# A change to a kernel

A Trainium2 kernel in raw Bass. Each change is traced through the code before it is run; then its result is given, and at the end why.

## The inputs

From the reference program:

~~~python
kernel_name = 'mk_early_fusion_d1_tok_img1024_r4_e7c503'
~~~

The reference program's inputs, by name, type and shape:

~~~text
x: float32 [32, 3, 224, 224]
txt: float32 [32, 128, 256]
L0_tok_W: float32 [256, 588]
L0_tok_b: float32 [256]
L0_attn_scale1: float32 [256]
L0_attn_scale2: float32 [256]
L0_attn_gamma: float32 [256]
L0_attn_qkv_w: float32 [768, 256]
L0_attn_proj_w: float32 [256, 256]
L0_attn_proj_b: float32 [256]
L0_attn_conv1_w: float32 [512, 256]
L0_attn_conv1_b: float32 [512]
L0_attn_conv2_w: float32 [256, 512]
L0_attn_conv2_b: float32 [256]
L0_ffn_W_fc: float32 [1024, 256]
L0_ffn_ln_w: float32 [1024]
L0_ffn_ln_b: float32 [1024]
L0_ffn_W_proj: float32 [256, 1024]
~~~

## The kernel

This version passes the check below. Parts that the changes do not touch are left out, as marked.

~~~python
import numpy as np
from contextlib import ExitStack
import concourse.bass as bass
from concourse import mybir
P = 128
BATCHES = 32
GRID, PATCH, CHANNELS = 16, 14, 3
PATCHES = GRID * GRID
PIXELS = CHANNELS * PATCH * PATCH
TEXT = 128
TOKENS = PATCHES + TEXT
TILES = TOKENS // P
IMAGE_TILES = PATCHES // P
DIM = 256
GROUPS = DIM // P
HEADS, HEAD = 16, 16
GROUP_HEADS = P // HEAD
HIDDEN = 512
HIDDEN_TILES = HIDDEN // P
WIDE = 1024
WIDE_TILES = WIDE // P
PAIRS = WIDE_TILES // 2
FULL = PIXELS // P
REST = PIXELS - FULL * P
LN_EPS = 1e-5
RMS_EPS = 1e-6
WEIGHT_SCALE = 64.0
KV_SCALE = 1.0 / 64
Q_SCALE = 16384.0
OUT_SCALE = 8.0
GELU_SCALE = 16.0
ATTN_SCALE = OUT_SCALE * WEIGHT_SCALE
MLP_SCALE = GELU_SCALE * WEIGHT_SCALE
SQUARE_SCALE = 1.0 / 16
RMS_FACTOR = (DIM ** 0.5 + RMS_EPS) / DIM ** 0.5
DEN_EPS = 1e-6 * Q_SCALE * KV_SCALE
FIRST_LOOPED, LAST_LOOPED = 6, 29
def build(nc, image, text, tok_w, tok_b, columns, rows, qkv_w, proj_w, conv1_w, conv2_w, fc_w,
          ffn_w, out):
    fp32, fp16, bf16 = mybir.dt.float32, mybir.dt.float16, mybir.dt.bfloat16
    ALU, ACT, AX = mybir.AluOpType, mybir.ActivationFunctionType, mybir.AxisListType
    out_v = out.rearrange("b (t p) e -> b p t e", p=P)
    ctx = ExitStack()
    with ctx:
        def sb(name, shape, dt=fp32):
            return ctx.enter_context(nc.sbuf_tensor(name, shape, dt))
        def sem(name):
            return ctx.enter_context(nc.semaphore(name))
# ... lines 49 to 51 left out
        conv1_hi, conv1_lo = (sb(f"conv1_{s}", [P, GROUPS, HIDDEN], fp16) for s in ("hi", "lo"))
        conv2_hi, conv2_lo = (sb(f"conv2_{s}", [P, HIDDEN_TILES, DIM], fp16) for s in ("hi", "lo"))
        fc_q = sb("fc_q", [P, GROUPS, WIDE], fp16)
        ffn_q = sb("ffn_q", [P, WIDE_TILES, DIM], fp16)
        attn_bias = sb("attn_bias", [P, DIM], bf16)
# ... lines 57 to 65 left out
        cols_all = sb("cols_all", [P, columns.shape[1]])
        scale1_cols, scale2_cols = cols_all[:, 0:GROUPS], cols_all[:, GROUPS:2 * GROUPS]
        conv1_bias = cols_all[:, 2 * GROUPS:2 * GROUPS + HIDDEN_TILES]
        ln_b_cols, ln_w_cols = (cols_all[:, 2 * GROUPS + HIDDEN_TILES + n * WIDE_TILES:][:, 0:WIDE_TILES]
                                for n in range(2))
        rows_all = sb("rows_all", [P, 3 * DIM])
        gamma_all, proj_b_all, conv2_b_all = (rows_all[:, n * DIM:(n + 1) * DIM] for n in range(3))
        tok_raw = sb("tok_raw", [P, FULL + 1, DIM])
        proj_raw = sb("proj_raw", [P, GROUPS, DIM])
        bias_rest = sb("bias_rest", [P, DIM])
# ... lines 76 to 79 left out
        threshold = sb("threshold", [P, 2, 3])
# ... lines 81 to 138 left out
        RAW = GROUPS * WIDE
        fc_raw, ffn_raw = g_flat[:, 0:RAW], g_square_flat[:, 0:RAW]
        conv1_raw = g_flat[:, RAW:RAW + GROUPS * HIDDEN].rearrange("p (n f) -> p n f", n=GROUPS)
        conv2_raw = g_square_flat[:, RAW:RAW + HIDDEN_TILES * DIM].rearrange("p (n f) -> p n f", n=HIDDEN_TILES)
        ffn_q32 = ffn_raw.rearrange("p (n f) -> p n f", n=WIDE_TILES)
        unread_abs = below = [x[:, 0:RAW] for x in (gw_hi_flat, gw_lo_flat)]
        hid_flat = hid[:, :, :].rearrange("p n f -> p (n f)")
        qkv_raw = hid_flat.rearrange("p (n f) -> p n f", n=GROUPS)
        ln_b_wide, ln_w_wide = (fc_raw[:, n * WIDE:(n + 1) * WIDE].rearrange("p (n f) -> p n f", n=WIDE_TILES)
                                for n in range(2))
        BANK = 512
        A, B, C, D = (ctx.enter_context(nc.psum_tensor(f"pair_{s}", [P, 2 * BANK], fp32)) for s in "ABCD")
        def by_token(pair):
            return pair[:, 0:TILES * DIM].rearrange("p (t e) -> p t e", t=TILES)
        def by_channel(pair):
            return pair[:, :].rearrange("p (g n) -> p g n", g=2)[:, :, 0:TOKENS]
# ... lines 155 to 161 left out
        ND = P + GROUP_HEADS
        read_ps = D[:, :].rearrange("p (g n) -> p g n", g=2)[:, :, 0:TILES * ND].rearrange(
            "p g (t n) -> p g t n", t=TILES)
        tok_ps = C[:, 0:BANK].rearrange("p (t e) -> p t e", t=IMAGE_TILES)
        readT_ps, aT_ps = by_channel(D), by_channel(B)
        attn_ps = by_token(A)
        ffn_ps = [C[:, BANK:BANK + DIM], C[:, 0:DIM], D[:, 0:DIM]]
        sums_ps = A[:, TOKENS:TOKENS + 2 * TILES]
        (tok_loaded, columns_loaded, qkv_loaded, rows_loaded, proj_loaded, conv1_loaded, conv2_loaded,
         fc_loaded, ffn_loaded) = (sem(f"{s}_loaded") for s in (
             "tok", "columns", "qkv", "rows", "proj", "conv1", "conv2", "fc", "ffn"))
        setup_done = sem("setup_done")
        ones_row_set = sem("ones_row_set")
        setup_chain = sem("setup_chain")
        pool_chain = sem("pool_chain")
        tok_ready, qkv_ready, ternary_ready, shift_ready = (
            sem(f"{s}_ready") for s in ("tok", "qkv", "ternary", "shift"))
        absolute_summed = sem("absolute_summed")
        wide_ready = sem("wide_ready")
        compared = sem("compared")
        pe_absolute, pe_shift = sem("pe_absolute"), sem("pe_shift")
        pixels_loaded = [sem(f"pixels_loaded{p}") for p in range(2)]
        text_loaded = [sem(f"text_loaded{p}") for p in range(2)]
        stored = [sem(f"stored{p}") for p in range(2)]
        (pe_kv01, pe_kv2, pe_xT, pe_q, pe_hT, pe_hid01, pe_hid23, pe_kv, pe_mlp, pe_read, pe_tok,
         pe_readT, pe_attn) = (sem(f"pe_{s}") for s in (
             "kv01", "kv2", "xT", "q", "hT", "hid01", "hid23", "kv", "mlp", "read", "tok",
             "readT", "attn"))
        pe_aT, act_aT, dve_aT = ([sem(f"{s}_aT{c}") for c in range(GROUPS)] for s in ("pe", "act", "dve"))
        pe_g = [sem(f"pe_g{j}") for j in range(PAIRS)]
        pe_ffn = [sem(f"pe_ffn{t}") for t in range(TILES)]
        pe_sums = sem("pe_sums")
        (act_k01, act_k2, act_k, act_xT, act_q_square, act_q, act_hT, act_hid01, act_hid23, act_h,
         act_readT, act_squares1, act_pixels) = (sem(f"act_{s}") for s in (
             "k01", "k2", "k", "xT", "q_square", "q", "hT", "hid01", "hid23", "h", "readT",
             "squares1", "pixels"))
        act_product = [sem(f"act_product{t}") for t in range(TILES)]
        act_exp_table = sem("act_exp_table")
        act_g, act_g_square = ([sem(f"act_{s}{j}") for j in range(PAIRS)] for s in ("g", "g_square"))
        (dve_v01, dve_v2, dve_xT, dve_q_hi, dve_q, dve_hT, dve_hid01_hi, dve_hid01, dve_hid23_hi,
# ... lines 202 to 218 left out
        def reached(engine, semaphore, count):
            if not isinstance(count, int) or count > 0:
                engine.wait_ge(semaphore, count)
        class Step:
            def __init__(self, pair, parity):
                self.looped = not isinstance(pair, int)
                step = 2 * pair + parity
                self.parity = parity
                self.embed, self.attn, self.mlp, self.ffn, self.finish, self.fetch = (
                    step + d if self.looped or 0 <= step + d < BATCHES else None
                    for d in (1, 0, -1, -2, -3, 2))
                if self.looped:
                    self.pair = pair
                else:
                    self.pair = step // 2
        def run(engine, body, ahead=None):
            for step in range(-1, FIRST_LOOPED):
                if ahead and step in ahead:
                    ahead[step]()
                body(Step(step // 2, step % 2))
            with engine.Fori(FIRST_LOOPED // 2, (LAST_LOOPED + 1) // 2) as pair:
                for parity in range(2):
                    body(Step(pair, parity))
            for step in range(LAST_LOOPED + 1, BATCHES + 3):
                body(Step(step // 2, step % 2))
        block = ctx.enter_context(nc.Block())
        @block.sync
        def _(sp):
            def fetch_pixels(parity, b):
                sp.dma_start(pixels[parity][:, 0:FULL, :],
                             image[b, 0:FULL * P, :].rearrange("(n p) f -> p n f", p=P)
                             ).then_inc(pixels_loaded[parity], 16)
                sp.dma_start(pixels[parity][0:REST, FULL, :],
                             image[b, FULL * P:PIXELS, :]).then_inc(pixels_loaded[parity], 16)
            sp.dma_start(pixels[0][:, 0:FULL, :], image[0, 0:FULL * P, :].rearrange("(n p) f -> p n f", p=P)
                         ).then_inc(pixels_loaded[0], 16)
            sp.wait_ge(ones_row_set, 1)
            sp.dma_start(pixels[0][0:REST, FULL, :], image[0, FULL * P:PIXELS, :]).then_inc(pixels_loaded[0], 16)
            sp.dma_start(tok_raw[:, 0:FULL, :], tok_w[0:FULL * P, :].rearrange("(n p) f -> p n f", p=P)
                         ).then_inc(tok_loaded, 16)
            sp.dma_start(tok_raw[0:REST, FULL, :], tok_w[FULL * P:PIXELS, :]).then_inc(tok_loaded, 16)
            sp.dma_start(tok_raw[REST:REST + 1, FULL, :], tok_b[None, :]).then_inc(tok_loaded, 16)
            sp.dma_start(fc_raw.rearrange("p (n f) -> p n f", n=GROUPS),
                         fc_w.rearrange("(n p) f -> p n f", p=P)).then_inc(fc_loaded, 16)
            sp.dma_start(ffn_raw.rearrange("p (n f) -> p n f", n=WIDE_TILES),
                         ffn_w.rearrange("(n p) f -> p n f", p=P)).then_inc(ffn_loaded, 16)
            fetch_pixels(1, 1)
            def body(s):
                if s.embed is not None:
                    p = 1 - s.parity
                    reached(sp, dve_hx, s.embed - 1)
                    sp.dma_start(h[p][:, IMAGE_TILES, :], text[s.embed, :, :]).then_inc(text_loaded[p], 16)
                if s.fetch is not None and not (isinstance(s.fetch, int) and s.fetch < 2):
                    reached(sp, act_pixels, s.fetch - 1)
                    reached(sp, dve_pixels, s.fetch - 1)
                    fetch_pixels(s.parity, s.fetch)
                if s.finish is not None:
                    p = 1 - s.parity
                    reached(sp, dve_result, s.finish + 1)
                    sp.dma_start(out_v[s.finish, :, :, :], result[p][:, :, :]).then_inc(stored[p], 16)
            run(sp, body)
            for p in range(2):
                sp.wait_ge(stored[p], 16 * (BATCHES // 2))
        @block.gpsimd
        def _(pool):
            G = nc.gpsimd
# ... lines 285 to 303 left out
            G.tensor_copy(block_mask[:, :, :], head_mask[:, :, None].to_broadcast([P, GROUP_HEADS, HEAD])
                          ).then_inc(setup_done, 1)
            def power(dst, src, n, done):
                return G.tensor_tensor(dst, src, minus_half[:, 0:n], ALU.pow).then_inc(done, 1)
            def body(s):
                def add_pair(src, part, done, ready, j):
                    b = s.ffn
                    reached(pool, ready[j], b + 1)
                    if j == 1:
                        reached(pool, ready[0], b + 1)
                        first = src[:, 0:2, :]
                    else:
                        reached(pool, done[j - 1], b + 1)
                        first = part[:, :, :]
                    G.tensor_tensor(part[:, :, :], first, src[:, 2 * j:2 * j + 2, :], ALU.add).then_inc(done[j], 1)
                def add_halves(part, total, parts_done, done):
                    b = s.ffn
                    reached(pool, parts_done[PAIRS - 1], b + 1)
                    G.tensor_tensor(total[:, :], part[:, 0, :], part[:, 1, :], ALU.add).then_inc(done, 1)
                def low_total(n):
                    b = s.ffn
                    reached(pool, act_total_hi[n], b + 1)
                    G.tensor_tensor(total_lo[:, n, :], (g_total, square_total)[n][:, :], total_hi[:, n, :],
                                    ALU.subtract).then_inc(pool_total[n], 1)
                def add_g(j):
                    if j == 1:
                        reached(pool, pool_g_total, s.ffn)
                    add_pair(g, g_part, pool_g_part, act_g, j)
                def add_square(j):
                    if j == 1:
                        reached(pool, pool_square_total, s.ffn)
                    add_pair(g_square, square_part, pool_square_part, act_g_square, j)
# ... lines 336 to 348 left out
                if s.mlp is not None:
                    b = s.mlp
                    reached(pool, dve_mv2, b + 1)
                    G.tensor_tensor(var2[:, :], mv2[:, :, 1], eps[:, 0:TILES], ALU.add).then_inc(pool_var2, 1)
                    reached(pool, pool_var2, b + 1)
                    reached(pool, dve_hn, b)
# ... lines 355 to 360 left out
                if s.embed is not None:
# ... lines 362 to 364 left out
                    power(rstd1[:, 0:TILES], mv1[:, :, 1], TILES, pool_rstd1)
                    G.tensor_tensor(var1[:, :], mv1[:, :, 1], eps[:, 0:TILES], ALU.add).then_inc(pool_var1, 1)
                    reached(pool, pool_var1, b + 1)
                    power(rstd1[:, TILES:2 * TILES], var1[:, :], TILES, pool_rstd1_eps)
# ... lines 369 to 390 left out
                if s.mlp is not None:
# ... lines 392 to 396 left out
                    G.tensor_tensor(h2s[1 - s.parity][:, :, :], h2[:, :, :],
                                    ln_shift[:, None, :].to_broadcast([P, TILES, DIM]), ALU.add).then_inc(pool_h2s, 1)
                if s.attn is not None:
                    b = s.attn
                    reached(pool, dve_hx, b + 1)
                    reached(pool, dve_h2, b)
                    G.tensor_tensor(hxb[:, :, :], hx[:, :, :], mlp_bias[:, None, :].to_broadcast([P, TILES, DIM]),
                                    ALU.add).then_inc(pool_hxb, 1)
            links = [3]
            def link(ins):
                links[0] += 1
                ins.then_inc(pool_chain, 1)
                pool.wait_ge(pool_chain, links[0])
            def biases():
                pool.wait_ge(rows_loaded, 16)
                G.tensor_tensor(mlp_bias[:, :], conv2_b_all, gamma_all, ALU.mult)
                link(G.tensor_tensor(bias_rest[:, :], proj_b_all, gamma_all, ALU.mult))
                link(G.tensor_tensor(bias_rest[:, :], bias_rest[:, :], attn_scale[:, 0:1].to_broadcast([P, DIM]), ALU.mult))
                for part in range(3):
                    at = slice(32 * part, 32 * part + 1)
                    link(G.tensor_copy(attn_bias[at, :], bias_rest[at, :]))
                    if part < 2:
                        link(G.tensor_copy(bias_part[:, :], bias_rest[:, :]))
                        link(G.tensor_tensor(bias_rest[:, :], bias_rest[:, :], bias_part[:, :], ALU.subtract))
            def ternary_weights():
                for which, dst in enumerate((fc_q, ffn_q)):
                    flat = dst[:, :, :].rearrange("p n f -> p (n f)")
                    pool.wait_ge(compared, which + 1)
                    last = G.tensor_tensor(flat, flat, below[which], ALU.subtract)
                last.then_inc(ternary_ready, 1)
            def ahead_of_attention():
                biases()
                ternary_weights()
            run(pool, body, {0: ahead_of_attention})
        @block.vector
        def _(dve):
            V = nc.vector
            links = [0]
            def link(ins):
                links[0] += 1
                ins.then_inc(setup_chain, 1)
                dve.wait_ge(setup_chain, links[0])
            def split(hi, lo, src):
                link(V.tensor_copy(hi, src))
                link(V.tensor_tensor(lo, src, hi, ALU.subtract))
            def split_scaled(hi, lo, raw, scale_cols):
                for i in range(GROUPS):
                    last = V.tensor_scalar(hi[:, i, :], raw[:, i, :], scale_cols[:, i:i + 1], None, ALU.mult)
                link(last)
                for i in range(GROUPS):
                    last = V.scalar_tensor_tensor(lo[:, i, :], raw[:, i, :], scale_cols[:, i:i + 1], hi[:, i, :],
                                                  ALU.mult, ALU.subtract)
                link(last)
            V.memset(pixels[0][64:P, FULL, :], 1.0)
            V.memset(pixels[1][64:P, FULL, :], 1.0)
            V.memset(tok_raw[64:P, FULL, :], 1.0).then_inc(ones_row_set, 1)
            def embedding_weights():
                split_pixels(0, 0)
                dve.wait_ge(tok_loaded, 16 * 3)
                link(V.tensor_scalar(tok_hi[:, :, :], tok_raw[:, :, :], WEIGHT_SCALE, None, ALU.mult))
                link(V.scalar_tensor_tensor(tok_lo[:, :, :], tok_raw[:, :, :], WEIGHT_SCALE, tok_hi[:, :, :],
                                            ALU.mult, ALU.subtract))
                V.memset(spacer[:, :], 0.0).then_inc(tok_ready, 1)
                dve.wait_ge(columns_loaded, 16)
                link(V.tensor_scalar(cols_all[:, 0:2 * GROUPS], cols_all[:, 0:2 * GROUPS], RMS_FACTOR * WEIGHT_SCALE,
                                     None, ALU.mult))
                dve.wait_ge(qkv_loaded, 16)
                split_scaled(qkv_hi, qkv_lo, qkv_raw, scale1_cols)
                V.tensor_copy(spacer[:, :], qkv_lo[:, 0, 0:1]).then_inc(qkv_ready, 1)
            def attention_weights():
                dve.wait_ge(setup_done, 1)
                dve.wait_ge(rows_loaded, 16)
                dve.wait_ge(proj_loaded, 16)
                for i in range(GROUPS):
                    last = V.scalar_tensor_tensor(proj_raw[:, i, :], proj_raw[:, i, :], WEIGHT_SCALE,
                                                  gamma_all, ALU.mult, ALU.mult)
                link(last)
                split(proj_hi[:, :, :], proj_lo[:, :, :], proj_raw[:, :, :])
                dve.wait_ge(pe_absolute, 1)
                link(V.tensor_scalar(threshold[:, :, 0], D[:, 0:2], 1.0 / (WIDE * DIM), 1e-6, ALU.mult, ALU.add))
                V.tensor_scalar(threshold[:, :, 1], threshold[:, :, 0], 0.5, None, ALU.mult)
                link(V.tensor_scalar(threshold[:, :, 2], threshold[:, :, 0], -0.5, None, ALU.mult))
                for which, (raw, above) in enumerate(((fc_raw, fc_q), (ffn_raw, ffn_q))):
                    V.tensor_scalar(below[which], raw, threshold[:, which, 2:3], None, ALU.is_lt)
                    V.tensor_scalar(above[:, :, :].rearrange("p n f -> p (n f)"), raw, threshold[:, which, 1:2], None,
                                    ALU.is_gt).then_inc(compared, 1)
            def mlp_weights():
                dve.wait_ge(conv1_loaded, 16)
                dve.wait_ge(conv2_loaded, 16)
                split_scaled(conv1_hi, conv1_lo, conv1_raw, scale2_cols)
                for i in range(HIDDEN_TILES):
                    last = V.scalar_tensor_tensor(conv2_raw[:, i, :], conv2_raw[:, i, :], WEIGHT_SCALE, gamma_all,
                                                  ALU.mult, ALU.mult)
                link(last)
                split(conv2_hi[:, :, :], conv2_lo[:, :, :], conv2_raw)
            def shift():
                dve.wait_ge(pe_shift, 1)
                V.tensor_copy(ln_weight_sum[:, :], D[:, DIM:2 * DIM])
                V.tensor_copy(ln_shift[:, :], D[:, 0:DIM]).then_inc(shift_ready, 1)
            def ternary_for_bias():
                dve.wait_ge(ternary_ready, 1)
                V.tensor_copy(ffn_q32, ffn_q[:, :, :])
                V.tensor_copy(ln_w_wide, ln_w_cols[:, :, None].to_broadcast([P, WIDE_TILES, P]))
                V.tensor_copy(ln_b_wide, ln_b_cols[:, :, None].to_broadcast([P, WIDE_TILES, P])
                              ).then_inc(wide_ready, 1)
            def split_pixels(b, p):
                reached(dve, act_pixels, b + 1)
                reached(dve, pe_tok, b)
                V.tensor_tensor(pixels_lo[:, :, :], pixels[p][:, :, :], pixels_hi[:, :, :],
                                ALU.subtract).then_inc(dve_pixels, 1)
            def body(s):
                def low(dst, ps, hi, b, ready, war, war_count, done):
                    reached(dve, ready, b + 1)
                    reached(dve, war, war_count)
                    V.tensor_tensor(dst, ps, hi, ALU.subtract).then_inc(done, 1)
                def split_g(j):
                    b = s.ffn
                    reached(dve, act_g[j], b + 1)
                    reached(dve, pe_ffn[TILES - 1], b)
                    for n in (2 * j, 2 * j + 1):
                        last = V.tensor_scalar(gw_hi[:, n, :], g[:, n, :], ln_w_cols[:, n:n + 1], None, ALU.mult)
                    last.then_inc(dve_gw_hi[j], 1)
                    reached(dve, dve_gw_hi[j], b + 1)
                    for n in (2 * j, 2 * j + 1):
                        last = V.scalar_tensor_tensor(gw_lo[:, n, :], g[:, n, :], ln_w_cols[:, n:n + 1], gw_hi[:, n, :],
                                                      ALU.mult, ALU.subtract)
                    last.then_inc(dve_gw[j], 1)
                def means():
                    b = s.finish
                    reached(dve, pe_sums, b + 1)
                    reached(dve, pool_g_var, b)
                    reached(dve, dve_centred, b)
                    V.tensor_scalar(g_mean[:, :], sums_ps[:, 0:TILES], 1.0 / WIDE, None, ALU.mult)
                    V.tensor_scalar(g_minus_mean[:, :], sums_ps[:, 0:TILES], -1.0 / WIDE, None, ALU.mult)
                    V.tensor_scalar(g_square_mean[:, :], sums_ps[:, TILES:2 * TILES], 1.0 / (WIDE * SQUARE_SCALE ** 2), LN_EPS,
                                    ALU.mult, ALU.add).then_inc(dve_g_means, 1)
                def finish():
                    b, p = s.finish, 1 - s.parity
# ... lines 535 to 547 left out
                    for t in range(TILES):
                        last = V.scalar_tensor_tensor(result[p][:, t, :], result[p][:, t, :], g_rstd[:, t:t + 1],
                                                      h2s[p][:, t, :], ALU.mult, ALU.add)
                    last.then_inc(dve_result, 1)
                if s.attn is not None:
# ... lines 553 to 555 left out
                    V.tensor_scalar(v[:, 0:2, :, 0:P].rearrange("p t g n -> p (t g) n"),
                                    kv01_ps[:, :, DIM:2 * DIM].rearrange("p t (g n) -> p t g n", g=GROUPS),
                                    1.0 / WEIGHT_SCALE, None, ALU.mult).then_inc(dve_v01, 1)
                    reached(dve, act_k2, b + 1)
                    V.tensor_scalar(v[:, 2, :, 0:P], kv2_ps[:, DIM:2 * DIM].rearrange("p (g n) -> p g n", g=GROUPS),
                                    1.0 / WEIGHT_SCALE, None, ALU.mult).then_inc(dve_v2, 1)
                if s.mlp is not None:
                    low(xT_lo[:, :, :], xT_ps, xT_hi[:, :, :], s.mlp, act_xT, pe_hid23, s.mlp, dve_xT)
                if s.ffn is not None:
                    low(hT_lo[:, :, :], hT_ps, hT_hi[:, :, :], s.ffn, act_hT, pe_g[PAIRS - 1], s.ffn, dve_hT)
                if s.finish is not None and s.attn is not None:
                    means()
                    finish()
# ... lines 569 to 576 left out
                if s.mlp is not None:
                    b = s.mlp
                    for at, ready, hi_done, done in ((0, act_hid01, dve_hid01_hi, dve_hid01),
                                                     (2, act_hid23, dve_hid23_hi, dve_hid23)):
                        reached(dve, ready, b + 1)
# ... lines 582 to 585 left out
                        V.scalar_tensor_tensor(hid_lo[:, at:at + 2, :], hid[:, at:at + 2, :], GELU_SCALE,
                                               hid_hi[:, at:at + 2, :], ALU.mult, ALU.subtract).then_inc(done, 1)
                if s.attn is not None:
                    b = s.attn
# ... lines 590 to 611 left out
                if s.mlp is not None:
# ... lines 613 to 616 left out
                    V.scalar_tensor_tensor(h2[:, :, :], mlp_ps, 1.0 / MLP_SCALE, hxb[:, :, :], ALU.mult,
                                           ALU.add).then_inc(dve_h2, 1)
                    reached(dve, dve_h2, b + 1)
                    for t in range(TILES):
# ... lines 621 to 627 left out
                if s.attn is not None:
                    b = s.attn
                    reached(dve, pe_read, b + 1)
                    V.tensor_scalar(den[:, :, :, :], read_ps[:, :, :, P:ND], DEN_EPS, 1.0 / OUT_SCALE,
                                    ALU.add, ALU.mult).then_inc(dve_den, 1)
                    reached(dve, dve_den, b + 1)
                    V.reciprocal(z[:, :, :, :], den[:, :, :, :]).then_inc(dve_z, 1)
                    reached(dve, dve_z, b + 1)
                    reached(dve, pe_readT, b)
                    for n in range(GROUPS):
                        last = V.tensor_tensor(
                            read[:, :, n * P:(n + 1) * P].rearrange("p t (a c) -> p t a c", c=HEAD),
                            read_ps[:, n, :, 0:P].rearrange("p t (a c) -> p t a c", c=HEAD),
                            z[:, n, :, :][:, :, :, None].to_broadcast([P, TILES, GROUP_HEADS, HEAD]), ALU.mult)
                    last.then_inc(dve_read, 1)
                    if not s.looped and b == 0:
                        ternary_for_bias()
                if s.ffn is not None:
                    split_g(2)
                    split_g(3)
                if s.embed is not None:
                    b, p = s.embed, 1 - s.parity
                    reached(dve, act_h, b + 1)
                    dve.wait_ge(text_loaded[p], 16 * (s.pair + 1 if s.parity == 0 else s.pair + 2))
                    for t in range(TILES):
                        last = V.bn_stats(stats1[:, t, :], h[p][:, t, :])
# ... lines 654 to 684 left out
                if s.attn is not None:
# ... lines 686 to 688 left out
                    V.scalar_tensor_tensor(hx[:, :, :], x1[:, :, :], 1.0 / ATTN_SCALE, h[p][:, :, :], ALU.mult,
                                           ALU.add).then_inc(dve_hx, 1)
                if s.mlp is not None:
                    b = s.mlp
# ... lines 693 to 699 left out
                    b = s.attn
                    reached(dve, pool_rms, b + 1)
                    reached(dve, pe_xT, b)
                    for t in range(TILES):
                        last = V.tensor_scalar(xn[:, t, :], x1[:, t, :], rms[:, t:t + 1], DIM ** 0.5, ALU.mult, ALU.mult)
                    last.then_inc(dve_xn, 1)
            run(dve, body, {-1: embedding_weights, 0: attention_weights, 1: mlp_weights, 2: shift})
        @block.scalar
        def _(act):
            S = nc.scalar
            act.wait_ge(setup_done, 1)
            S.activation(unread_exp[:, :], eps[:, 0:1], ACT.Exp).then_inc(act_exp_table, 1)
            act.wait_ge(pixels_loaded[0], 32)
            act.dma_start(cols_all[:, :], columns).then_inc(columns_loaded, 16)
            act.dma_start(qkv_raw[:, :, :], qkv_w.rearrange("(n p) f -> p n f", p=P)).then_inc(qkv_loaded, 16)
            act.dma_start(rows_all[:, :], rows.to_broadcast([P, 3 * DIM])).then_inc(rows_loaded, 16)
            act.dma_start(proj_raw[:, :, :], proj_w.rearrange("(n p) f -> p n f", p=P)).then_inc(proj_loaded, 16)
            act.dma_start(conv1_raw, conv1_w.rearrange("(n p) f -> p n f", p=P)).then_inc(conv1_loaded, 16)
            act.dma_start(conv2_raw, conv2_w.rearrange("(n p) f -> p n f", p=P)).then_inc(conv2_loaded, 16)
            def high_pixels(b, p, loaded):
                act.wait_ge(pixels_loaded[p], 32 * loaded)
                reached(act, pe_tok, b)
                S.activation(pixels_hi[:, :, :], pixels[p][:, :, :], ACT.Copy).then_inc(act_pixels, 1)
            def absolute_sums():
                act.wait_ge(fc_loaded, 16)
                act.wait_ge(ffn_loaded, 16)
                for n, raw in enumerate((fc_raw, ffn_raw)):
                    last = S.activation(unread_abs[n], raw, ACT.Abs, accum_out=absolute_sum[:, n:n + 1])
                last.then_inc(absolute_summed, 1)
                act.wait_ge(columns_loaded, 16)
            def body(s):
                def high(dst, ps, b, ready, war, war_count, done):
                    reached(act, ready, b + 1)
                    reached(act, war, war_count)
                    S.activation(dst, ps, ACT.Copy).then_inc(done, 1)
                def gelu(j):
                    b = s.ffn
                    reached(act, pe_g[j], b + 1)
                    reached(act, dve_gw[j], b)
                    reached(act, act_g_square[j], b)
                    reached(act, pool_g_part[max(j, 1)], b)
                    S.activation(g[:, 2 * j:2 * j + 2, :], g_ps[j], ACT.Gelu).then_inc(act_g[j], 1)
                def high_total(n):
                    b = s.ffn
                    reached(act, (pool_g_total, pool_square_total)[n], b + 1)
                    reached(act, pe_sums, b)
                    S.activation(total_hi[:, n, :], (g_total, square_total)[n][:, :], ACT.Copy
                                 ).then_inc(act_total_hi[n], 1)
                def take_product(t):
                    b = s.ffn
                    reached(act, pe_ffn[t], b + 1)
                    reached(act, dve_centred, b)
                    S.activation(product[:, t, :], ffn_ps[t], ACT.Copy).then_inc(act_product[t], 1)
                def square(j):
                    b = s.ffn
                    reached(act, act_g[j], b + 1)
                    reached(act, pool_square_part[max(j, 1)], b)
                    S.activation(g_square[:, 2 * j:2 * j + 2, :], g[:, 2 * j:2 * j + 2, :],
                                 ACT.Square, scale=SQUARE_SCALE).then_inc(act_g_square[j], 1)
# ... lines 759 to 814 left out
                if s.embed is not None:
                    for c in range(GROUPS):
                        high(aT_hi[:, c, :], aT_ps[:, c, :], s.embed, pe_aT[c], pe_q, s.embed, act_aT[c])
                if s.attn is not None:
                    b = s.attn
# ... lines 820 to 824 left out
                if s.ffn is not None:
                    take_product(2)
                    high_total(0)
                if s.embed is not None:
                    reached(act, act_exp_table, s.embed + 1)
                    S.activation(unread_exp[:, :], eps[:, 0:1], ACT.Exp).then_inc(act_exp_table, 1)
                if s.ffn is not None:
                    high_total(1)
            def ahead_of_embedding():
                high_pixels(0, 0, 1)
                absolute_sums()
            run(act, body, {-1: ahead_of_embedding})
        @block.tensor
        def _(pe):
            T = nc.tensor
            def ahead_of_embedding():
                pe.wait_ge(tok_ready, 1)
            def ahead_of_attention():
                pe.wait_ge(setup_done, 1)
                pe.wait_ge(absolute_summed, 1)
                T.matmul(D[:, 0:2], ones_f[:, :], absolute_sum[:, :], start=True, stop=True).then_inc(pe_absolute, 1)
                pe.wait_ge(qkv_ready, 1)
            def ahead_of_ffn():
                pe.wait_ge(wide_ready, 1)
                pe.wait_ge(dve_readT, 2)
                for n in range(WIDE_TILES):
                    last = T.matmul(D[:, 0:DIM], ln_b_wide[:, n, :], ffn_q32[:, n, :], start=n == 0,
                                    stop=n == WIDE_TILES - 1)
                for n in range(WIDE_TILES):
                    last = T.matmul(D[:, DIM:2 * DIM], ln_w_wide[:, n, :], ffn_q32[:, n, :], start=n == 0,
                                    stop=n == WIDE_TILES - 1)
                last.then_inc(pe_shift, 1)
            def three(dst, pairs, bias=None):
                products = []
                for (s_hi, s_lo), (m_hi, m_lo) in pairs:
                    products += [(s_hi, m_hi), (s_hi, m_lo), (s_lo, m_hi)]
                if bias is not None:
                    products.append((ones_bf[:, :], bias))
                for n, (stationary, mov) in enumerate(products):
                    last = T.matmul(dst, stationary, mov, start=n == 0, stop=n == len(products) - 1)
                return last
            def tile(x, c, t):
                return x[:, c, t * P:(t + 1) * P]
            def turn(ps, src, groups_done=None):
                for c in range(GROUPS):
                    for t in range(TILES):
                        last = T.transpose(ps[:, c, t * P:(t + 1) * P], src[:, t, c * P:(c + 1) * P], identity[:, :])
                    if groups_done:
                        last.then_inc(groups_done[c], 1)
                return last
            def body(s):
                def keys_values(t, ps):
                    return three(ps, [((tile(aT_hi, c, t), tile(aT_lo, c, t)),
                                             (qkv_hi[:, c, DIM:], qkv_lo[:, c, DIM:])) for c in range(GROUPS)])
                def wide(j):
                    for half in range(2):
                        w = slice((2 * j + half) * P, (2 * j + half + 1) * P)
                        n = 0
                        for c in range(GROUPS):
                            for part in (hT_hi, hT_lo):
                                last = T.matmul(g_ps[j][:, half, :], fc_q[:, c, w], part[:, c, :], start=n == 0, stop=n == 3)
                                n += 1
                    last.then_inc(pe_g[j], 1)
                def narrow(t):
                    n = 0
                    for w in range(WIDE_TILES):
                        if t == 0 and w % 2 == 0:
                            reached(pe, dve_gw[w // 2], s.ffn + 1)
                        for part in (gw_hi, gw_lo):
                            last = T.matmul(ffn_ps[t], tile(part, w, t), ffn_q[:, w, :], start=n == 0,
                                            stop=n == 2 * WIDE_TILES - 1)
                            n += 1
                    last.then_inc(pe_ffn[t], 1)
                def sums():
                    for n in range(2):
                        reached(pe, pool_total[n], s.finish + 1)
                        for t in range(TILES):
                            at = n * TILES + t
                            for part in (total_hi, total_lo):
                                last = T.matmul(sums_ps[:, at:at + 1], tile(part, n, t), ones_16[:, 0:1],
                                                start=part is total_hi, stop=part is total_lo)
                    last.then_inc(pe_sums, 1)
# ... lines 907 to 978 left out
                        reached(pe, dve_g_means, s.finish + 1)
                    for n in range(GROUPS):
                        for t in range(TILES):
                            last = T.matmul(kv_ps[:, n, :], k[:, t, n * P:(n + 1) * P], v[:, t, n, :],
                                            start=t == 0, stop=t == TILES - 1)
                    last.then_inc(pe_kv, 1)
                if s.ffn is not None:
                    if s.mlp is not None:
                        reached(pe, act_hid01, s.mlp + 1)
                    wide(1)
                if s.mlp is not None:
                    b = s.mlp
                    reached(pe, dve_hid01, b + 1)
# ... lines 992 to 997 left out
                if s.ffn is not None:
                    if s.attn is not None:
                        reached(pe, dve_kv, s.attn + 1)
                    elif s.finish is not None:
                        reached(pe, dve_g_means, s.finish + 1)
                    wide(2)
                if s.attn is not None:
                    b = s.attn
                    reached(pe, dve_kv, b + 1)
                    reached(pe, dve_q, b + 1)
                    if s.ffn is not None:
                        reached(pe, act_g[0], s.ffn + 1)
                    for t in range(TILES):
                        for n in range(GROUPS):
                            last = three(read_ps[:, n, t, :],
                                         [((tile(q_hi, n, t), tile(q_lo, n, t)), (kv_hi[:, n, :], kv_lo[:, n, :]))])
                    last.then_inc(pe_read, 1)
                if s.ffn is not None:
                    reached(pe, act_g[1], s.ffn + 1)
                    wide(3)
                if s.embed is not None:
                    b, p = s.embed, 1 - s.parity
                    reached(pe, dve_pixels, b + 1)
                    if s.mlp is not None:
                        reached(pe, dve_h2, s.mlp + 1)
                    elif s.attn is not None:
                        reached(pe, act_q_square, s.attn + 1)
                    for t in range(IMAGE_TILES):
                        last = three(tok_ps[:, t, :],
                                     [tuple(tuple(x[0:P if n < FULL else REST + 1, n, cut] for x in pair)
# ... lines 1028 to 1035 left out
                if s.ffn is not None:
                    if s.mlp is not None:
                        reached(pe, dve_h2, s.mlp + 1)
                    narrow(0)
                    if s.embed is not None:
                        reached(pe, act_h, s.embed + 1)
                    narrow(1)
                if s.attn is not None:
                    b = s.attn
                    reached(pe, dve_readT, b + 1)
                    if s.ffn is not None:
                        reached(pe, act_g[2], s.ffn + 1)
                    for t in range(TILES):
                        last = three(attn_ps[:, t, :],
                                     [((tile(readT_hi, c, t), tile(readT_lo, c, t)), (proj_hi[:, c, :], proj_lo[:, c, :]))
                                      for c in range(GROUPS)], bias=attn_bias[:, :])
                    last.then_inc(pe_attn, 1)
                if s.embed is not None:
                    b, p = s.embed, 1 - s.parity
                    reached(pe, dve_a, b + 1)
                    if s.ffn is not None:
                        reached(pe, act_g[3], s.ffn + 1)
                    elif s.mlp is not None:
                        reached(pe, act_hid01, s.mlp + 1)
                    turn(aT_ps, a[p], pe_aT)
# ... lines 1061 to 1065 left out
_INS = ["image", "text", "tok_w", "tok_b", "columns", "rows", "qkv_w", "proj_w", "conv1_w", "conv2_w",
        "fc_w", "ffn_w"]
def kernel(x, txt, L0_tok_W, L0_tok_b, L0_attn_scale1, L0_attn_scale2, L0_attn_gamma, L0_attn_qkv_w,
# ... lines 1069 to 1074 left out
    columns = np.concatenate([np.asarray(c).reshape(-1, P).T for c in (
        L0_attn_scale1, L0_attn_scale2, L0_attn_conv1_b, L0_ffn_ln_b, L0_ffn_ln_w)], axis=1)
    rows = np.concatenate([np.asarray(r)[None] for r in (
        L0_attn_gamma, L0_attn_proj_b, L0_attn_conv2_b)], axis=1)
# ... lines 1079 to 1083 left out
    for name, array in zip(_INS, given):
        array = np.ascontiguousarray(array)
        arrays[f"in_{name}"] = array
        args.append(nc.dram_tensor(f"in_{name}", array.shape, mybir.dt.from_np(array.dtype),
                                   kind="ExternalInput").ap())
    out = nc.dram_tensor("out", (BATCHES, TOKENS, DIM), mybir.dt.float32, kind="ExternalOutput").ap()
# ... lines 1090 to 1093 left out
~~~

## The check

Each version is built for the chip and then run in the instruction-level simulator with its race detector on. The run must end, and the outputs must be finite and agree with the reference within bounds. A version can fail by a data race, a semaphore race, a deadlock, NaN or inf, wrong values, a read of memory that it has not written, or a refusal by the build. The simulator fills memory that was never written with NaN and refuses most reads of bytes that still belong to an earlier tile. The race detector takes semaphore waits and drains, with what follows from them, as order. Queue order serves between TensorE's matmuls and transposes, except in the row-tile case below; on another engine it does not order a compute instruction's write after an earlier compute instruction's read, whatever the distance. It also counts as data races, when nothing orders them, two engines on one PSUM bank and 32-partition quadrant, reads included; two matmuls from different row tiles of one tiling mode into one bank and quadrant; and two Pool instructions in which different Q7 cores both read or both write the same 16 partitions, the cores being counted from each operand's start partition. A wait on an engine's compute instruction covers its earlier compute instructions. Most reads of SBUF or PSUM bytes last written under another tensor's name are refused, padding included.

## Change 1, to the kernel above

~~~diff
--- before.py
+++ after.py
@@ -178,6 +178,8 @@
             sem(f"{s}_ready") for s in ("tok", "qkv", "ternary", "shift"))
         absolute_summed = sem("absolute_summed")
         wide_ready = sem("wide_ready")
+        bias_ready = sem("bias_ready")
+        absolute_taken = sem("absolute_taken")
         compared = sem("compared")
         pe_absolute, pe_shift = sem("pe_absolute"), sem("pe_shift")
         pixels_loaded = [sem(f"pixels_loaded{p}") for p in range(2)]
@@ -244,6 +246,8 @@
         block = ctx.enter_context(nc.Block())
         @block.sync
         def _(sp):
+            def by_row(w):
+                return w.rearrange("(n p) f -> p n f", p=P)
             def fetch_pixels(parity, b):
                 sp.dma_start(pixels[parity][:, 0:FULL, :],
                              image[b, 0:FULL * P, :].rearrange("(n p) f -> p n f", p=P)
@@ -258,13 +262,19 @@
                          ).then_inc(tok_loaded, 16)
             sp.dma_start(tok_raw[0:REST, FULL, :], tok_w[FULL * P:PIXELS, :]).then_inc(tok_loaded, 16)
             sp.dma_start(tok_raw[REST:REST + 1, FULL, :], tok_b[None, :]).then_inc(tok_loaded, 16)
-            sp.dma_start(fc_raw.rearrange("p (n f) -> p n f", n=GROUPS),
-                         fc_w.rearrange("(n p) f -> p n f", p=P)).then_inc(fc_loaded, 16)
-            sp.dma_start(ffn_raw.rearrange("p (n f) -> p n f", n=WIDE_TILES),
-                         ffn_w.rearrange("(n p) f -> p n f", p=P)).then_inc(ffn_loaded, 16)
+            for dst, src, loaded in ((cols_all[:, :], columns, columns_loaded), (qkv_raw, by_row(qkv_w), qkv_loaded),
+                                     (h[0][:, IMAGE_TILES, :], text[0, :, :], text_loaded[0]),
+                                     (conv1_raw, by_row(conv1_w), conv1_loaded),
+                                     (rows_all[:, :], rows.to_broadcast([P, 3 * DIM]), rows_loaded),
+                                     (proj_raw[:, :, :], by_row(proj_w), proj_loaded)):
+                sp.dma_start(dst, src).then_inc(loaded, 16)
             fetch_pixels(1, 1)
+            for dst, src, loaded in ((conv2_raw, by_row(conv2_w), conv2_loaded),
+                                     (fc_raw.rearrange("p (n f) -> p n f", n=GROUPS), by_row(fc_w), fc_loaded),
+                                     (ffn_q32, by_row(ffn_w), ffn_loaded)):
+                sp.dma_start(dst, src).then_inc(loaded, 16)
             def body(s):
-                if s.embed is not None:
+                if s.embed is not None and (s.looped or s.embed > 0):
                     p = 1 - s.parity
                     reached(sp, dve_hx, s.embed - 1)
                     sp.dma_start(h[p][:, IMAGE_TILES, :], text[s.embed, :, :]).then_inc(text_loaded[p], 16)
@@ -414,7 +424,7 @@
                 link(G.tensor_tensor(bias_rest[:, :], bias_rest[:, :], attn_scale[:, 0:1].to_broadcast([P, DIM]), ALU.mult))
                 for part in range(3):
                     at = slice(32 * part, 32 * part + 1)
-                    link(G.tensor_copy(attn_bias[at, :], bias_rest[at, :]))
+                    G.tensor_copy(attn_bias[at, :], bias_rest[at, :]).then_inc(bias_ready, 1)
                     if part < 2:
                         link(G.tensor_copy(bias_part[:, :], bias_rest[:, :]))
                         link(G.tensor_tensor(bias_rest[:, :], bias_rest[:, :], bias_part[:, :], ALU.subtract))
@@ -450,6 +460,12 @@
             V.memset(pixels[0][64:P, FULL, :], 1.0)
             V.memset(pixels[1][64:P, FULL, :], 1.0)
             V.memset(tok_raw[64:P, FULL, :], 1.0).then_inc(ones_row_set, 1)
+            def ternary_for_bias():
+                dve.wait_ge(ternary_ready, 1)
+                V.tensor_copy(ffn_q32, ffn_q[:, :, :])
+                V.tensor_copy(ln_w_wide, ln_w_cols[:, :, None].to_broadcast([P, WIDE_TILES, P]))
+                V.tensor_copy(ln_b_wide, ln_b_cols[:, :, None].to_broadcast([P, WIDE_TILES, P])
+                              ).then_inc(wide_ready, 1)
             def embedding_weights():
                 split_pixels(0, 0)
                 dve.wait_ge(tok_loaded, 16 * 3)
@@ -463,6 +479,7 @@
                 dve.wait_ge(qkv_loaded, 16)
                 split_scaled(qkv_hi, qkv_lo, qkv_raw, scale1_cols)
                 V.tensor_copy(spacer[:, :], qkv_lo[:, 0, 0:1]).then_inc(qkv_ready, 1)
+                conv1_weights()
             def attention_weights():
                 dve.wait_ge(setup_done, 1)
                 dve.wait_ge(rows_loaded, 16)
@@ -472,18 +489,23 @@
                                                   gamma_all, ALU.mult, ALU.mult)
                 link(last)
                 split(proj_hi[:, :, :], proj_lo[:, :, :], proj_raw[:, :, :])
+            def mean_absolute():
                 dve.wait_ge(pe_absolute, 1)
-                link(V.tensor_scalar(threshold[:, :, 0], D[:, 0:2], 1.0 / (WIDE * DIM), 1e-6, ALU.mult, ALU.add))
+                V.tensor_scalar(threshold[:, :, 0], D[:, 0:2], 1.0 / (WIDE * DIM), 1e-6, ALU.mult, ALU.add
+                                ).then_inc(absolute_taken, 1)
+            def compare_ternary():
+                dve.wait_ge(absolute_taken, 1)
                 V.tensor_scalar(threshold[:, :, 1], threshold[:, :, 0], 0.5, None, ALU.mult)
                 link(V.tensor_scalar(threshold[:, :, 2], threshold[:, :, 0], -0.5, None, ALU.mult))
                 for which, (raw, above) in enumerate(((fc_raw, fc_q), (ffn_raw, ffn_q))):
                     V.tensor_scalar(below[which], raw, threshold[:, which, 2:3], None, ALU.is_lt)
                     V.tensor_scalar(above[:, :, :].rearrange("p n f -> p (n f)"), raw, threshold[:, which, 1:2], None,
                                     ALU.is_gt).then_inc(compared, 1)
-            def mlp_weights():
+            def conv1_weights():
                 dve.wait_ge(conv1_loaded, 16)
+                split_scaled(conv1_hi, conv1_lo, conv1_raw, scale2_cols)
+            def conv2_weights():
                 dve.wait_ge(conv2_loaded, 16)
-                split_scaled(conv1_hi, conv1_lo, conv1_raw, scale2_cols)
                 for i in range(HIDDEN_TILES):
                     last = V.scalar_tensor_tensor(conv2_raw[:, i, :], conv2_raw[:, i, :], WEIGHT_SCALE, gamma_all,
                                                   ALU.mult, ALU.mult)
@@ -493,12 +515,6 @@
                 dve.wait_ge(pe_shift, 1)
                 V.tensor_copy(ln_weight_sum[:, :], D[:, DIM:2 * DIM])
                 V.tensor_copy(ln_shift[:, :], D[:, 0:DIM]).then_inc(shift_ready, 1)
-            def ternary_for_bias():
-                dve.wait_ge(ternary_ready, 1)
-                V.tensor_copy(ffn_q32, ffn_q[:, :, :])
-                V.tensor_copy(ln_w_wide, ln_w_cols[:, :, None].to_broadcast([P, WIDE_TILES, P]))
-                V.tensor_copy(ln_b_wide, ln_b_cols[:, :, None].to_broadcast([P, WIDE_TILES, P])
-                              ).then_inc(wide_ready, 1)
             def split_pixels(b, p):
                 reached(dve, act_pixels, b + 1)
                 reached(dve, pe_tok, b)
@@ -559,6 +575,9 @@
                     reached(dve, act_k2, b + 1)
                     V.tensor_scalar(v[:, 2, :, 0:P], kv2_ps[:, DIM:2 * DIM].rearrange("p (g n) -> p g n", g=GROUPS),
                                     1.0 / WEIGHT_SCALE, None, ALU.mult).then_inc(dve_v2, 1)
+                    if not s.looped and b == 0:
+                        conv2_weights()
+                        mean_absolute()
                 if s.mlp is not None:
                     low(xT_lo[:, :, :], xT_ps, xT_hi[:, :, :], s.mlp, act_xT, pe_hid23, s.mlp, dve_xT)
                 if s.ffn is not None:
@@ -641,7 +660,7 @@
                             z[:, n, :, :][:, :, :, None].to_broadcast([P, TILES, GROUP_HEADS, HEAD]), ALU.mult)
                     last.then_inc(dve_read, 1)
                     if not s.looped and b == 0:
-                        ternary_for_bias()
+                        compare_ternary()
                 if s.ffn is not None:
                     split_g(2)
                     split_g(3)
@@ -703,19 +722,12 @@
                     for t in range(TILES):
                         last = V.tensor_scalar(xn[:, t, :], x1[:, t, :], rms[:, t:t + 1], DIM ** 0.5, ALU.mult, ALU.mult)
                     last.then_inc(dve_xn, 1)
-            run(dve, body, {-1: embedding_weights, 0: attention_weights, 1: mlp_weights, 2: shift})
+            run(dve, body, {-1: embedding_weights, 0: attention_weights, 1: ternary_for_bias, 2: shift})
         @block.scalar
         def _(act):
             S = nc.scalar
             act.wait_ge(setup_done, 1)
             S.activation(unread_exp[:, :], eps[:, 0:1], ACT.Exp).then_inc(act_exp_table, 1)
-            act.wait_ge(pixels_loaded[0], 32)
-            act.dma_start(cols_all[:, :], columns).then_inc(columns_loaded, 16)
-            act.dma_start(qkv_raw[:, :, :], qkv_w.rearrange("(n p) f -> p n f", p=P)).then_inc(qkv_loaded, 16)
-            act.dma_start(rows_all[:, :], rows.to_broadcast([P, 3 * DIM])).then_inc(rows_loaded, 16)
-            act.dma_start(proj_raw[:, :, :], proj_w.rearrange("(n p) f -> p n f", p=P)).then_inc(proj_loaded, 16)
-            act.dma_start(conv1_raw, conv1_w.rearrange("(n p) f -> p n f", p=P)).then_inc(conv1_loaded, 16)
-            act.dma_start(conv2_raw, conv2_w.rearrange("(n p) f -> p n f", p=P)).then_inc(conv2_loaded, 16)
             def high_pixels(b, p, loaded):
                 act.wait_ge(pixels_loaded[p], 32 * loaded)
                 reached(act, pe_tok, b)
@@ -726,7 +738,6 @@
                 for n, raw in enumerate((fc_raw, ffn_raw)):
                     last = S.activation(unread_abs[n], raw, ACT.Abs, accum_out=absolute_sum[:, n:n + 1])
                 last.then_inc(absolute_summed, 1)
-                act.wait_ge(columns_loaded, 16)
             def body(s):
                 def high(dst, ps, b, ready, war, war_count, done):
                     reached(act, ready, b + 1)
@@ -832,18 +843,19 @@
                     high_total(1)
             def ahead_of_embedding():
                 high_pixels(0, 0, 1)
-                absolute_sums()
-            run(act, body, {-1: ahead_of_embedding})
+                act.wait_ge(columns_loaded, 16)
+            run(act, body, {-1: ahead_of_embedding, 0: absolute_sums})
         @block.tensor
         def _(pe):
             T = nc.tensor
             def ahead_of_embedding():
                 pe.wait_ge(tok_ready, 1)
             def ahead_of_attention():
+                pe.wait_ge(qkv_ready, 1)
+            def mean_absolute():
                 pe.wait_ge(setup_done, 1)
                 pe.wait_ge(absolute_summed, 1)
                 T.matmul(D[:, 0:2], ones_f[:, :], absolute_sum[:, :], start=True, stop=True).then_inc(pe_absolute, 1)
-                pe.wait_ge(qkv_ready, 1)
             def ahead_of_ffn():
                 pe.wait_ge(wide_ready, 1)
                 pe.wait_ge(dve_readT, 2)
@@ -982,6 +994,8 @@
                             last = T.matmul(kv_ps[:, n, :], k[:, t, n * P:(n + 1) * P], v[:, t, n, :],
                                             start=t == 0, stop=t == TILES - 1)
                     last.then_inc(pe_kv, 1)
+                    if not s.looped and s.attn == 0:
+                        mean_absolute()
                 if s.ffn is not None:
                     if s.mlp is not None:
                         reached(pe, act_hid01, s.mlp + 1)
@@ -1007,6 +1021,8 @@
                     reached(pe, dve_q, b + 1)
                     if s.ffn is not None:
                         reached(pe, act_g[0], s.ffn + 1)
+                    elif b == 0:
+                        pe.wait_ge(absolute_taken, 1)
                     for t in range(TILES):
                         for n in range(GROUPS):
                             last = three(read_ps[:, n, t, :],
@@ -1043,6 +1059,8 @@
                 if s.attn is not None:
                     b = s.attn
                     reached(pe, dve_readT, b + 1)
+                    if not s.looped and b == 0:
+                        pe.wait_ge(bias_ready, 3)
                     if s.ffn is not None:
                         reached(pe, act_g[2], s.ffn + 1)
                     for t in range(TILES):
~~~

### Trace

1. The diff, hunk by hunk.
- New semaphores `bias_ready` and `absolute_taken`.
- SP gains the helper `by_row`.
- SP now issues the loads of `cols_all`, `qkv_raw`, `h[0][:, IMAGE_TILES, :]` (text 0), `conv1_raw`, `rows_all` and `proj_raw`, then `fetch_pixels(1, 1)`, then `conv2_raw`, `fc_raw` and `ffn_q32`. The body skips the text load for `embed == 0`.
- Pool `biases`: the copy into `attn_bias[at, :]` loses `link` and increments `bias_ready` instead.
- DVE: `ternary_for_bias` moves up in the text.
- DVE: `conv1_weights()` runs at the end of `embedding_weights`.
- DVE: `attention_weights` is cut into itself, `mean_absolute` (reads `D[:, 0:2]`, increments `absolute_taken`) and `compare_ternary`. `mlp_weights` is cut into `conv1_weights` and `conv2_weights`.
- DVE: the old `ternary_for_bias` text is removed.
- DVE body, step 0: `conv2_weights(); mean_absolute()` after `dve_v2`.
- DVE body, step 0: `compare_ternary()` after `dve_read`.
- DVE `ahead`: step 1 runs `ternary_for_bias`.
- ACT loses six DMAs and the wait on `pixels_loaded[0]` in front of them.
- ACT: the `columns_loaded` wait moves into `ahead_of_embedding`, `absolute_sums` to step 0.
- PE: `mean_absolute` is split out and called after `pe_kv` at `attn == 0`.
- PE waits `absolute_taken >= 1` before the `read_ps` matmuls at b = 0.
- PE waits `bias_ready >= 3` before the `attn_ps` matmuls at b = 0.

2. SP loads. Each load keeps its own semaphore and +16. Text 0 moves ahead of the body: step -1 has parity 1, so p = 0, and DVE waits `text_loaded[0] >= 16 * (pair + 2)` with pair = -1, which is 16. The hoisted load supplies it, and the skipped body load keeps the total unchanged. The skipped wait was `reached(sp, dve_hx, -1)`, a no-op. The destinations are first writes, and `conv1_raw` and `fc_raw` are disjoint ranges of `g_flat`. The removed `pixels_loaded[0] >= 32` wait is repeated inside `high_pixels(0, 0, 1)`. `conv1_weights` reads `scale2_cols` after the linked scaling of `cols_all`. Closed.

3. The position of Pool's setup. `run(pool, body, {0: ahead_of_attention})` is unchanged, and `run` calls `ahead[step]()` before `body(Step(...))`. So before any instruction of Pool's step-0 body, Pool runs `biases()` and then `ternary_weights()`, which holds `pool.wait_ge(compared, which + 1)` for 1 and 2. Pool's step-0 body cannot begin until `compared` reaches 2.

4. Who increments `compared`? Only the `is_gt` instruction, now in `compare_ternary`. Before the change it ran in DVE's ahead of step 0. Now it runs in DVE's step-0 body after `last.then_inc(dve_read, 1)`. The question is whether anything DVE meets before that point in step 0 needs Pool's step-0 body.

5. DVE's path in step 0 (embed = 1, attn = 0, mlp, ffn and finish all None):
- `attention_weights` waits on setup and loads.
- The v block waits on `act_k2 >= 1`.
- `mean_absolute` waits on `pe_absolute >= 1`.
- The left-out attention block produces `dve_kv` and `dve_q`.
- The read block waits on `pe_read >= 1`.
- Then comes `compare_ternary`.

The printed Pool body for step 0 has the embed block (`pool_rstd1`, `pool_var1`, `pool_rstd1_eps`) and the `hxb` add. The embed block serves image 1 and follows DVE's `bn_stats` of embed 1, which stands after `compare_ternary` in DVE's body. The `hxb` add waits on `dve_hx >= 1`, also later. DVE's wait on `pool_rms` stands at the end of its body. Among printed lines no cycle runs through Pool. Pool lines 336 to 348 and 369 to 390 and DVE lines 569 to 576, 582 to 585 and 590 to 611 are left out, so Pool work needed before `dve_read` cannot be tested there.

6. `pe_absolute` against `pe_kv`. PE reaches `mean_absolute` after the kv matmuls, which read `v` and `k`. DVE increments `dve_v01` and `dve_v2` before it waits on `pe_absolute`. ACT runs `absolute_sums` ahead of step 0, gated only by `fc_loaded` and `ffn_loaded`, so `absolute_summed` arrives regardless. PE then waits `dve_kv >= 1`, which DVE produces after its `mean_absolute`, and `pe_absolute` has been issued by then. The chain is acyclic.

7. PSUM bank 0 of D. PE writes `D[:, 0:2]`, DVE reads it behind `pe_absolute`, and PE overwrites D through `read_ps` behind `absolute_taken >= 1`. The `elif b == 0` is evaluated only when `s.ffn` is None, so never on a loop register. It is true at step 0 only, since step 1 has b = 1. The definition of `kv_ps` is left out, so whether it shares D is not decidable. `ahead_of_ffn` writes D behind `wide_ready`, now raised at DVE's ahead of step 1, and behind `dve_readT >= 2`. `ternary_ready` follows `compared == 2` in step 0, so that wait is met.

8. `below` and `fc_raw`. ACT writes `unread_abs` (the same bytes as `below`) and reads `fc_raw`. DVE writes `below` after `absolute_summed`, `pe_absolute` and `absolute_taken`. `ternary_for_bias` overwrites `ffn_raw` and `fc_raw` after `ternary_ready`, which follows `compared >= 2`, a wait that covers DVE's earlier reads. `threshold[:, :, 0]` is read behind `absolute_taken`, and columns 1 and 2 behind the link. All ordered.

9. Neighbours of the unlinked copy in `biases`, run by hand. `pool_chain` starts at 3.
- Link 4 is the gamma multiply, and link 5 is the `attn_scale` multiply, which writes `bias_rest`.
- part 0: `G.tensor_copy(attn_bias[0:1], bias_rest[0:1])` is issued with no wait after it.
- The next instruction is `G.tensor_copy(bias_part[:, :], bias_rest[:, :])`, linked as 6.
- The subtract then writes `bias_rest`. The wait on link 6 covers the earlier copy, so write-after-read is closed.

The pair of copies remains. In part 0 the operand starts at partition 0, so core 0 reads partitions 0 to 15 in both instructions: same core, no conflict.

10. part 1: `at = slice(32, 33)`. The copy reads `bias_rest[32:33]` after link 7. The check counts cores from each operand's start partition, so core 0 reads partition 32. The following `G.tensor_copy(bias_part[:, :], bias_rest[:, :])` starts at partition 0, so partitions 32 to 47 of `bias_rest` are read by core 2. `bias_rest` is `[P, DIM]`, so the slice covers them. Two different Q7 cores read the same 16 partitions. Is there a wait between the two? The old `link` gave one. Now the first copy only increments `bias_ready`, and Pool never waits on `bias_ready`; only PE does. The Trainium skill's "GPSIMD Engine Reference" warns that consecutive Pool instructions are no barrier between cores, each core starting the next instruction when its own share is done. The check names this read-read pair as a data race. Nothing printed closes it.

11. part 2: the copy from partition 64 follows link 9. The next Pool instruction stands behind `compared >= 1` and touches `fc_q` and `below`, other tensors. PE's `bias_ready >= 3` counts three increments from one engine, all before the `attn_bias` read.

12. Weighing. The pair in step 10 is unordered on every schedule. It precedes Pool's wait on `compared`, so it is met before any possible stall of step 5. That stall is unshown, as is a bank overlap in step 7. The forecast is a data race on `bias_rest` between the unlinked copy at partition 32 and the full copy into `bias_part`.

Verdict before the run: it fails with a data race (chance of passing: 17 in 100).

### Result

The version failed with a data race.

~~~text
RaceCondition: Serialization hazard (Pool instruction with Q7 core 0 reading SBUF partitions 32-47 then Pool instruction with Q7 core 2 reading SBUF partitions 32-47): the earlier instruction is Pool instruction #32 and engine Pool is only synchronized with Pool instructions through #31 when the current instruction issues; two Q7 cores both reading, or both writing, the same 16 SBUF partitions at the same time can corrupt data and hang the Pool engine (seen on trn2 hardware). Make the Pool engine wait for the earlier instruction's completion before it issues the current one.
Earlier instruction:
I-237 :  PL TensorCopy wait:S[pool_chain]>=7 out=[dt.bfloat16@attn_bias_set+8192:[[256, 1], [1, 256]]] in=[dt.float32@bias_rest_set+8192:[[256, 1], [1, 256]]]  update:S[bias_ready]++1
Current instruction:
I-238 :  PL TensorCopy out=[dt.bfloat16@bias_part_set:[[256, 128], [1, 256]]] in=[dt.float32@bias_rest_set:[[256, 128], [1, 256]]]  update:S[pool_chain]++1
~~~

## Trying a fix

Step 10 found it: instruction #32, the part 1 copy, reads partitions 32-47 on core 0; the `bias_part` copy reads them on core 2, with Pool synchronized only through #31. Step 11 missed the same slip before `ternary_weights`. Pool must await each `bias_ready` increment, part 2's included.

~~~diff
--- before.py
+++ after.py
@@ -426,4 +426,5 @@
                     at = slice(32 * part, 32 * part + 1)
                     G.tensor_copy(attn_bias[at, :], bias_rest[at, :]).then_inc(bias_ready, 1)
+                    pool.wait_ge(bias_ready, part + 1)
                     if part < 2:
                         link(G.tensor_copy(bias_part[:, :], bias_rest[:, :]))
~~~

Each copy now completes before the next Pool instruction issues, and counts 1, 2 and 3 match the three increments, so `links` and PE's wait for 3 stay valid. No new cycle arises, since each wait follows its own increment. The remaining risk is a fault hidden until now: left-out Pool work needed before `compare_ternary` could deadlock, or `kv_ps` could share D's bank. Neither is shown, so a pass is more likely than not. Chance of passing: 77 in 100.

The patched version passed the check.

The run confirms that the awaits on `bias_ready` clear the race and expose no other failure; the patched version was not run on a chip. The patch cures it by real order, giving up the unlinked copies' overlap with Pool's next work. "Pool must await each" overstates: part 0's copies both start at partition 0. The part 2 wait closes a pair readable in the code, but no run tested it alone.

## Why change 1 failed

The check decides the case: two Pool instructions in which different Q7 cores both read, or both write, the same 16 partitions need between them a Pool wait or drain that covers the first, with cores counted from each operand's start partition. In the original kernel `link` gave that wait after every copy into `attn_bias`. The message says that such a pair can corrupt data and hang the Pool engine, as seen on trn2.

The trace in hindsight. Step 10 decided it, and the link count of steps 9 and 10 holds. Step 11 is false where it clears the part 2 copy because the next Pool instruction touches "other tensors". The check counts partitions, not tensors: core 0 reads partition 64 in that copy, and core 4 reads partitions 64-79 in the first subtract of `ternary_weights`. The wait on `compared` does not order them, since no printed line makes DVE's increment follow that copy. The patched version's wait for part 2, `bias_ready >= 3`, orders this pair too. Steps 5 and 7 left doubts on left-out lines: a stall of Pool at `compared`, and `kv_ps` sharing a bank with `D[:, 0:2]`. The patched version keeps both arrangements unchanged and passes, so neither is a fault in the simulator.

To carry over. When a change swaps a Pool instruction's self-wait for an increment that only another engine awaits, compare its operands' start partitions, on every loop trip, with those of each Pool instruction up to the next wait or drain that covers it. If different Q7 cores, counted from those starts, both read or both write the same 16 partitions, whichever tensors hold them, the checker requires a Pool wait or drain between the two that covers the first.
